# A change to a kernel

A Trainium2 kernel in Tile for eight cores. Each change is traced through the code before it is run; then its result is given, and at the end why.

## The inputs

From the reference program:

~~~python
kernel_name = 'mk_audio_tower_d2_tok_audfeat512_r4_1dc763'
~~~

The reference program's inputs, by name, type and shape, before any split over the cores:

~~~text
x: bfloat16 [64, 256, 64]
L0_tok_weight: bfloat16 [128, 192]
L0_tok_bias: bfloat16 [1, 128]
L0_attn_W_v: bfloat16 [128, 128]
L0_attn_W_theta: bfloat16 [128, 128]
L0_ffn_Wq: bfloat16 [1024, 128]
L0_ffn_bq: bfloat16 [1024]
L0_ffn_keys: bfloat16 [8, 2, 128, 64]
L0_ffn_w_down_embed: bfloat16 [16384, 128]
L0_ffn_w_up_embed: bfloat16 [16384, 128]
L1_attn_Wq: bfloat16 [128, 512]
L1_attn_Wk: bfloat16 [128, 512]
L1_attn_Wv: bfloat16 [128, 512]
L1_attn_Wo: bfloat16 [512, 128]
L1_attn_bo: bfloat16 [128]
L1_ffn_attn_w: bfloat16 [128, 1]
L1_ffn_attn_b: bfloat16 [1]
L1_ffn_gate_w: bfloat16 [128, 8]
L1_ffn_gate_b: bfloat16 [8]
L1_ffn_w1: bfloat16 [8, 128, 512]
L1_ffn_b1: bfloat16 [8, 512]
L1_ffn_w2: bfloat16 [8, 512, 128]
L1_ffn_b2: bfloat16 [8, 128]
~~~

## The kernel

This version passes the check below. Parts that the changes do not touch are left out, as marked.

~~~python
import numpy as np
import ml_dtypes
import concourse.bass as bass
import concourse.tile as tile
from concourse import mybir
BF = mybir.dt.bfloat16
F32 = mybir.dt.float32
I32 = mybir.dt.int32
U32 = mybir.dt.uint32
ALU = mybir.AluOpType
ACTF = mybir.ActivationFunctionType
AX = mybir.AxisListType
PSUM = bass.MemoryType.PSUM
DRAM = bass.MemoryType.DRAM
# ... lines 15 to 20 stand in the diff
    def __init__(self, tc, ins, outs):
        self.tc, self.nc, self.ins, self.outs = tc, tc.nc, ins, outs
    def const(self, arr, dt, name):
        nc = self.nc
        t = self.wp.tile(list(arr.shape), dt, name=name)
        src = nc.inline_tensor(arr, name="c_" + name)
        nc.scalar.dma_start(out=t[:], in_=src[tuple(slice(None) for _ in arr.shape)])
        return t
    def pin(self):
        self.nc.scalar.preload_act_table_set("natural_log_exp_and_others")
    def bankpair(self):
        return self.psX.tile([128, 2, 512], F32, name="px2")
    def bank(self, dt=F32):
        return self.psM.tile([128, 512 if dt == F32 else 1024], dt, name="pm")
    def scratch(self, dt=F32):
        return self.psX.tile([128, 1024 if dt == F32 else 2048], dt, name="px2")
    def bankc(self, dt=F32):
        return self.psC.tile([128, 512 if dt == F32 else 1024], dt, name="pc")
# ... lines 39 to 55 stand in the diff
        nc.vector.tensor_tensor(out=out[:, lo:hi], in0=xc[:, 0:n], in1=rs[:, 0:n], op=ALU.mult)
    def run(self):
        tc, nc, ins = self.tc, self.nc, self.ins
        from contextlib import ExitStack
        with ExitStack() as es:
            P = lambda **k: es.enter_context(tc.tile_pool(**k))
            T = dict(reuse_waits="tile")
            self.wp = P(name="w", bufs=1)
            self.dp = P(name="dram", bufs=1, space=DRAM)
            self.lp = P(name="lnp", bufs=2, **T)
            self.ip = P(name="gidx", bufs=1, **T)
            self.gp = P(name="g", bufs=4, **T)
            self.gt2 = P(name="g2", bufs=2, **T)
            with ExitStack() as ds:
# ... lines 70 to 77 stand in the diff
                    for _ in zip(self.front(0), self.front(1)):
# ... lines 79 to 107 stand in the diff
            if next(c, None) is not None:
                live.append(c)
        self.live = live
        if self.gchunks and self.gpos <= self.clock and not self.live:
            self.start_chunk()
# ... lines 113 to 117 left out
    def flush(self, n):
        while self.gchunks and self.gchunks[0][0] < n:
            self.clock = max(self.clock, self.gpos)
            self.step()
        while self.live:
# ... lines 123 to 155 stand in the diff
        self.identf = self.const(np.eye(128).astype(np.float32), F32, "identf")
        self.wdn, self.wu = [], self.pw.tile([128, 128, 128], BF, name="wu")
        wd = ins["L0_ffn_w_down_embed"].rearrange("(i j) d -> i j d", j=128)
        wu = ins["L0_ffn_w_up_embed"].rearrange("(i j) d -> i j d", j=128)
# ... lines 160 to 166 stand in the diff
        self.iota = self.pw.tile([128, 128, CP], BF, name="iota")
        nc.gpsimd.iota(self.iota[:], [[1, 128], [0, CP]], base=0, channel_multiplier=0, allow_small_or_imprecise_dtypes=True)
    def load_back(self):
        nc, ins, wp = self.nc, self.ins, self.bw
# ... lines 171 to 176 left out
        self.aw = []
        for k in "qkv":
            t = wp.tile([128, 512], BF, name="aw" + k)
# ... lines 180 to 183 left out
        self.wp, keep = wp, self.wp
# ... lines 185 to 189 left out
        self.wp = keep
# ... lines 191 to 203 left out
        pt = self.bank(BF)
# ... lines 205 to 213 left out
        nc.tensor.matmul(pa[:, 128:136], self.ones[0:1, 0:128], self.fgb[:], start=True, stop=True)
        self.gbb = wp.tile([128, 8], F32, name="gbb")
        nc.vector.tensor_copy(out=self.gbb[:], in_=pa[:, 128:136])
        self.xn1 = wp.tile([128, N], BF, name="xn1")
        self.xn2 = wp.tile([128, N], BF, name="xn2")
# ... lines 219 to 227 stand in the diff
        nc.tensor.transpose(pt[:, 256:384], self.wv0[:, 0, :], self.identb[:])
        nc.tensor.transpose(pt[:, 384:512], self.wv0[:, 1, :], self.identb[:])
        nc.vector.tensor_copy(out=self.wt1[:], in_=pt[:, 0:128])
        nc.vector.tensor_copy(out=self.wt2[:], in_=pt[0:64, 128:256])
# ... lines 232 to 242 stand in the diff
        for j in range(4):
# ... lines 244 to 251 stand in the diff
        nc.tensor.matmul(ph[:, 0:HALF], self.wt1[:], s1[:].rearrange("p b n -> p (b n)"), start=True, stop=False)
        nc.tensor.matmul(ph[:, 0:HALF], self.wt2[:], s2[:].rearrange("p b n -> p (b n)"), start=False, stop=False)
        nc.tensor.matmul(ph[:, 0:HALF], self.tb[:], self.ones[0:1, 0:HALF], start=False, stop=True)
        nc.vector.tensor_copy(out=h[:, lo:hi], in_=ph[:, 0:HALF])
# ... lines 256 to 262 stand in the diff
            nc.tensor.matmul(pv[0:S, j // 2, (j % 2) * 256:(j % 2) * 256 + 256], xn[:, b * S:b * S + S], self.wtv[:], start=True, stop=True)
        nc.scalar.copy(tv[:, 0:2, :], pv[0:S, 0, :].rearrange("p (a b) -> p a b", a=2))
        nc.vector.tensor_copy(out=tv[:, 2:4, :], in_=pv[0:S, 1, :].rearrange("p (a b) -> p a b", a=2))
        yield
# ... lines 267 to 273 stand in the diff
            b = hf * 4 + j
            o = po[:, j * S:j * S + S]
            nc.tensor.matmul(o, tv[:, j, 128:256], self.onesS[:], start=True, stop=False)
            nc.tensor.matmul(o, kv[:, j, :], xn[:, b * S:b * S + S], start=False, stop=True)
        nc.vector.tensor_tensor(out=h[:, lo:hi], in0=h[:, lo:hi], in1=po[:, 0:HALF], op=ALU.add)
        yield
        for _ in self.layernorm(h, q, lo, hi):
            yield
# ... lines 282 to 295 stand in the diff
        for g in range(2):
            pm = self.bankpair()
            for j in range(4):
                hh = g * 4 + j
# ... lines 300 to 305 left out
        for g in range(2):
# ... lines 307 to 312 left out
            nc.scalar.copy(bias[:, g * 4:g * 4 + 4, :, :], pm[0:1].rearrange("p c (a b) -> p a c b", a=4))
        self.M, self.bias = M, bias
    def build_tables(self):
        nc = self.nc
        tv = self.table[:, :].rearrange("(i j) (s d) -> i j s d", j=128, s=2)
# ... lines 318 to 333 stand in the diff
        bf = self.bias[:].rearrange("d h c e -> d (h c e)")
        v = sp.tile([128, 8, 2, 8], F32, name="v16")
        for j in range(4):
# ... lines 337 to 355 left out
        for (a0, na, nb, o) in ((0, 1, 8, 0), (1, 1, 4, 8), (2, 2, 2, 12), (4, 4, 1, 16)):
# ... lines 357 to 359 left out
            if na == 1:
                A = lambda t: t.to_broadcast([T, 8, nb])
# ... lines 362 to 380 left out
        code = self.ip.tile([128, 8, 8], I32, name="code%d" % n0)
# ... lines 382 to 384 left out
        self.code = code
    def soft(self, name, n):
        nc = self.nc
        ex = self.ip.tile([128, n, 8, 8], F32, name="ex" + name)
        nc.gpsimd.memset(ex[:], 0.0)
        return ex
    def softmax(self, ex, n):
        nc = self.nc
        nc.scalar.activation(out=ex[:], in_=ex[:], func=ACTF.Exp)
        es = self.sp.tile([128, n, 8], F32, name="es%d" % n)
        nc.vector.tensor_reduce(out=es[:], in_=ex[:], axis=AX.X, op=ALU.add)
        nc.vector.reciprocal(out=es[:], in_=es[:])
        wt = self.sp.tile([128, n, 64], BF, name="wt%d" % n)
        nc.vector.tensor_tensor(out=wt[:].rearrange("p r (h k) -> p r h k", h=8), in0=ex[:], in1=es[:].unsqueeze(3).to_broadcast([128, n, 8, 8]), op=ALU.mult)
        return wt
    def gather_idx(self, n0, T, code):
        nc, sp = self.nc, self.sp
        P = T // 2
        cw = sp.tile([128, 64], F32, name="cw")
        nc.vector.tensor_copy(out=cw[0:T, :].rearrange("p (h k) -> p h k", h=8), in_=code[0:T])
        pt = self.scratch()
        nc.tensor.transpose(pt[0:64, 0:T], cw[0:T, :], self.identf[0:T, 0:T])
        idx = self.ip.tile([128, 64], U32, name="idx%d" % n0)
        pv = pt[0:64, 0:T].rearrange("p (a t) -> p a t", t=2)
        for t in range(2):
            nc.vector.tensor_copy(out=idx[t * 64:t * 64 + 64, 0:P], in_=pv[:, :, t])
        return idx
    def gather_wm(self, n0, T, wt, idx):
        nc, sp = self.nc, self.sp
        P = T // 2
        wm = self.ip.tile([128, 64, 2], BF, name="wm%d" % n0)
        nc.vector.memset(wm[:], 0.0)
        pt = self.scratch(BF)
        nc.tensor.transpose(pt[0:64, 0:T], wt[0:T, :], self.identb[0:T, 0:T])
# ... lines 419 to 430 stand in the diff
        gt = self.gt2.tile([128, CH, 128], BF, name="gt")
        nc.scalar.copy(gt[:, 0:n, :], pg[:, 0:n * 128].rearrange("p (a b) -> p a b", b=128))
        yield 1
        pxo = self.bank()
        px, po = pxo[:, 0:2 * n], pxo[:, 32:32 + 2 * n]
        for j in range(n):
            nc.tensor.matmul(px[:, 2 * j:2 * j + 2], gt[:, j, :], self.q[:, n0 + 2 * j:n0 + 2 * j + 2], start=True, stop=True)
        ge = self.gt2.tile([128, 2 * CH], BF, name="ge")
        if self.in_back:
            x = self.gt2.tile([128, 2 * CH], F32, name="gex")
            u = self.gt2.tile([128, 2 * CH], F32, name="geu")
            x, u = x[:, 0:2 * n], u[:, 0:2 * n]
            nc.vector.tensor_copy(out=x, in_=px)
            nc.vector.tensor_tensor(out=u, in0=x, in1=x, op=ALU.mult)
            nc.vector.tensor_scalar(out=u, in0=u, scalar1=0.044715, scalar2=1.0, op0=ALU.mult, op1=ALU.add)
            nc.vector.tensor_tensor(out=u, in0=u, in1=x, op=ALU.mult)
            nc.scalar.activation(out=u, in_=u, func=ACTF.Exp, scale=-2.0 * float(np.sqrt(2.0 / np.pi)))
            nc.vector.tensor_scalar(out=u, in0=u, scalar1=1.0, scalar2=None, op0=ALU.add)
            nc.vector.reciprocal(out=u, in_=u)
            nc.vector.tensor_tensor(out=ge[:, 0:2 * n], in0=u, in1=x, op=ALU.mult)
        else:
            nc.scalar.activation(out=ge[:, 0:2 * n], in_=px, func=ACTF.Gelu_apprx_tanh)
        yield 1
        V = self.gt2.tile([128, 2 * CH], BF, name="V")
        nc.vector.tensor_tensor(out=V[:, 0:2 * n], in0=ge[:, 0:2 * n], in1=wm[:, c0:c0 + n, :].rearrange("p a t -> p (a t)"), op=ALU.mult)
# ... lines 456 to 463 stand in the diff
        ij = sp.tile([128, 2, 64], I32, name="ij")
        cf = code[0:T].rearrange("p h k -> p (h k)")
        nc.vector.tensor_scalar(out=ij[0:T, 0, :], in0=cf, scalar1=7, scalar2=None, op0=ALU.logical_shift_right)
# ... lines 467 to 473 stand in the diff
            pv = pt[k * 64:k * 64 + 64, 0:T].rearrange("p (a t) -> p a t", t=2)
            for t in range(2):
                nc.vector.tensor_copy(out=ijw[t * 64:t * 64 + 64, k, 0:P], in_=pv[:, :, t])
        return ijw
# ... lines 478 to 484 stand in the diff
            nc.vector.tensor_copy(out=ijw[t * 64:t * 64 + 64, 2, 0:P], in_=pv[:, :, t])
    def dense_x(self, n0, T, gx):
        nc = self.nc
        for j0 in range(0, 128, 8):
            ps = self.bankpair()
            for j in range(8):
                nc.tensor.matmul(ps[:, j // 4, (j % 4) * T:(j % 4 + 1) * T], self.wdT[:, j0 + j, :], self.q[:, n0:n0 + T], start=True, stop=True)
            nc.scalar.activation(out=gx[:, 0:T, j0:j0 + 8].rearrange("p n (a j) -> p a j n", a=2), in_=ps[:, :, 0:4 * T].rearrange("p a (j n) -> p a j n", n=T), func=ACTF.Gelu_apprx_tanh)
            yield 1
# ... lines 494 to 501 stand in the diff
        nc.vector.tensor_tensor(out=A[:, :, 0:cn], in0=io, in1=bc(0), op=ALU.is_equal)
        yield
        nc.vector.tensor_tensor(out=A[:, :, 0:cn], in0=A[:, :, 0:cn], in1=bc(2), op=ALU.mult)
        yield
        nc.vector.tensor_tensor(out=Bm[:, :, 0:cn], in0=io, in1=bc(1), op=ALU.is_equal)
    def g_matmul(self, k, c0, g0, n, AB):
        A, Bm = AB
        pg = self.bankpair()
        for j in range(n):
            for t in range(2):
                pr = slice(t * 64, t * 64 + 64)
                self.nc.tensor.matmul(pg[:, t, j * 128:(j + 1) * 128], A[pr, :, g0 + j], Bm[pr, :, g0 + j], start=True, stop=True)
        return pg
    def g_evac(self, pg, n, direct):
# ... lines 516 to 522 stand in the diff
        r0 = 2 * (c0 + g0)
        gv = self.gx[k][:, r0:r0 + 2 * n, :]
        if direct:
            gv = gv.rearrange("p (j t) e -> p j t e", t=2)
        self.nc.vector.tensor_tensor(out=gv, in0=src, in1=gv, op=ALU.mult)
    def up(self, k):
        nc = self.nc
        n0, T = DT[k]
        po = self.bankc()
        for j in range(128):
# ... lines 533 to 579 stand in the diff
                pass
            AB = {chunks[0]: self.AB}
            groups = []
# ... lines 583 to 590 stand in the diff
                    if oh is not None:
                        for _ in oh:
                            pass
                    oh = None
                    if ci + 1 < len(chunks):
# ... lines 596 to 602 stand in the diff
                prev = (src, k, c0, g0, n, direct)
                last = i + 1 == len(groups) or groups[i + 1][0] != ci
                if last and oh is not None:
                    for _ in oh:
                        pass
                    oh = None
                if i + 1 < len(groups):
                    nx = groups[i + 1]
# ... lines 611 to 633 stand in the diff
            for u in ups:
                for _ in u:
                    pass
# ... lines 637 to 680 stand in the diff
        ls = slice(l0, l0 + S)
        pqv = self.bankpair()
        nc.tensor.matmul(pqv[0:S, 0, :], xs, self.aw[0][:], start=True, stop=True)
        nc.tensor.matmul(pqv[0:S, 1, :], xs, self.aw[2][:], start=True, stop=True)
# ... lines 685 to 696 left out
        pt = self.bank(BF)
# ... lines 698 to 730 left out
        nc.scalar.copy(at[:, :, ls], pa[:, 0:344].rearrange("p (c n) -> p c n", c=4)[:, :, 0:S])
        yield 1
    def gate(self, b0, b1):
        nc, sp = self.nc, self.sp
# ... lines 735 to 742 stand in the diff
        gt = ps[0:S, 0, 128:128 + 8 * nb].rearrange("p (b e) -> p b e", e=8)
        for b in range(nb):
            xb = xn[:, lo + b * S:lo + b * S + S]
# ... lines 746 to 748 left out
        for b in range(nb):
            nc.tensor.matmul(gt[:, b, :], xn[:, lo + b * S:lo + b * S + S], self.fgw[:], start=True, stop=True)
        m = sp.tile([128, 1], F32, name="fm")
        nc.vector.tensor_reduce(out=m[0:PB], in_=a, axis=AX.X, op=ALU.max)
# ... lines 753 to 758 stand in the diff
        pt = self.bank()
# ... lines 760 to 765 stand in the diff
        z = z[:, 0:nb]
        gl = sp.tile([128, 4, 8], F32, name="fgl")
        gl = gl[:, 0:nb]
        bc = lambda ap: ap.to_broadcast([128, nb, 8])
# ... lines 770 to 775 stand in the diff
        ge = sp.tile([128, 4, 8], F32, name="fge")
# ... lines 777 to 793 stand in the diff
        n, nb = hi - lo, b1 - b0
# ... lines 795 to 801 stand in the diff
                hs = slice(lo + b * S, lo + b * S + S)
                nc.vector.scalar_tensor_tensor(out=self.h[:, hs], in0=eo[:, bs], scalar=self.gates[:, b0 + b, e:e + 1], in1=self.h[:, hs], op0=ALU.mult, op1=ALU.add)
        def first(e, c2):
            ps = self.bankpair()
            for a in range(2):
                c = c2 * 2 + a
                nc.tensor.matmul(ps[:, a, 0:n], self.w1[:, e, c * 128:(c + 1) * 128], xs, start=True, stop=True)
            return ps
        units = [(e, c2) for e in range(8) for c2 in range(2)]
# ... lines 811 to 817 stand in the diff
            for a in range(2):
                c = c2 * 2 + a
                nc.scalar.activation(out=ht[:, c, 0:n], in_=ps[:, a, 0:n], func=ACTF.Gelu, bias=self.b12[:, e * 4 + c:e * 4 + c + 1])
            if c2 == 0 and prev is not None:
                finish(*prev)
            if c2 == 1:
                p2 = self.bank()
                for c in range(4):
                    nc.tensor.matmul(p2[:, 0:n], self.w2[:, e * 4 + c, :], ht[:, c, 0:n], start=(c == 0), stop=(c == 3))
                prev = (e, p2)
# ... lines 828 to 834 stand in the diff
        for j in range(f):
            nc.tensor.transpose(pt[0:S, j * 128:(j + 1) * 128], hv[:, j, :], self.identb[:])
        mine = self.bw.tile([128, f * 128], BF, name="mine%d" % b0)
        every = self.bw.tile([128, 8, f * 128], BF, name="every%d" % b0)
# ... lines 839 to 841 left out
        with tc.collective(replica_groups=[list(range(8))], shared_outs=[every[:]], sems=1) as cc:
            (recv,) = cc.sems
            cc.remote_dma_broadcast_einops(every[:], mine[:], remote_sem=recv, repeat="R p f -> S p R f")
# ... lines 845 to 853 stand in the diff
~~~

## The check

Each version is built for the chip and then run in the instruction-level simulator with its race detector on. The run must end, and the outputs must be finite and agree with the reference within bounds. A version can fail by a data race, a semaphore race, a deadlock, NaN or inf, wrong values, a read of memory that it has not written, or a refusal by the build. The simulator fills memory that was never written with NaN and refuses most reads of bytes that still belong to an earlier tile. Tile gives a tile its slot at its first write; tiles of one tag take their slots in the order in which the code first writes them, while other ready work may be reordered; a deadlock over slots is found when the kernel is built.

## Change 1, to the kernel above

~~~diff
--- before.py
+++ after.py
@@ -15,6 +15,14 @@
 B, S, D = 8, 85, 128
 N = B * S
 HALF = 4 * S
+CP, CH = 12, 8
+DT = [(0, 106), (106, 106), (212, 106), (318, 108)]
+GT = [(425, 128), (552, 128)]
+DEND = 425
+GXB = 108 * 128 * 2
+GROUPS = [(0, 5), (5, 8)]
+GMAX = 5 * S
+TX = 108
 def input_shard_spec():
     return {"x": (("core_a", "core_b", "hbm"), None, None)}
 class K:
@@ -39,17 +47,17 @@
     def layernorm(self, h, out, lo, hi):
         nc = self.nc
         n = hi - lo
-        hb = self.lp.tile([128, HALF], BF, name="ln_hb")
+        hb = self.lp.tile([128, GMAX], BF, name="ln_hb")
         nc.scalar.copy(hb[:, 0:n], h[:, lo:hi])
         ps = self.bankpair()
         mp, vp = ps[:, 0, 0:n], ps[:, 1, 0:n]
         nc.tensor.matmul(mp, self.onesd[:], hb[:, 0:n], start=True, stop=True)
-        xc = self.lp.tile([128, HALF], F32, name="ln_xc")
+        xc = self.lp.tile([128, GMAX], F32, name="ln_xc")
         nc.vector.tensor_tensor(out=xc[:, 0:n], in0=h[:, lo:hi], in1=mp, op=ALU.subtract)
         yield
         nc.scalar.activation(out=hb[:, 0:n], in_=xc[:, 0:n], func=ACTF.Square)
         nc.tensor.matmul(vp, self.onesd[:], hb[:, 0:n], start=True, stop=True)
-        rs = self.lp.tile([128, HALF], F32, name="ln_rs")
+        rs = self.lp.tile([128, GMAX], F32, name="ln_rs")
         yield
         nc.scalar.activation(out=rs[:, 0:n], in_=vp, func=ACTF.Ln, bias=self.eps[:])
         nc.scalar.activation(out=rs[:, 0:n], in_=rs[:, 0:n], func=ACTF.Exp, scale=-0.5)
@@ -70,8 +78,9 @@
                 D = lambda **k: ds.enter_context(tc.tile_pool(**k))
                 self.pw = D(name="pw", bufs=1, **T)
                 self.sp = D(name="ps", bufs=2, **T)
-                with (tc.tile_pool(name="fw", bufs=1, **T) as self.fw, tc.tile_pool(name="fs", bufs=2, **T) as self.fs,
-                      tc.tile_pool(name="wdn", bufs=4, **T) as self.wdp, tc.tile_pool(name="il", bufs=3, **T) as self.ilp, ExitStack() as pst):
+                self.ap = D(name="arena", bufs=1, **T)
+                self.fo = 0
+                with ExitStack() as pst:
                     self.psum(pst, "f", 2, 2, 2)
                     self.setup()
                     self.front_weights()
@@ -79,29 +88,22 @@
                         pass
                     self.peer_weights()
                     self.build_tables()
-                self.gxp = D(name="gx", bufs=2, **T)
-                self.op = D(name="oh", bufs=2, **T)
                 with ExitStack() as pst:
                     self.psum(pst, "d", 3, 1, 1)
                     self.dense()
             with tc.tile_pool(name="bw", bufs=1, **T) as self.bw, tc.tile_pool(name="bs", bufs=4, **T) as self.sp, ExitStack() as pst:
-                self.psum(pst, "b", 2, 2, 2)
+                self.psum(pst, "b", 3, 2, 0)
                 self.load_back()
                 with tc.manual_schedule(engines={mybir.EngineType.PE, mybir.EngineType.Activation, mybir.EngineType.DVE}):
-                    (a0, a1), (b0, b1) = GROUPS
-                    self.drive(self.back(a0, a1))
-                    self.flush(N)
-                    for _ in self.experts(a0, a1):
-                        pass
-                    for _ in self.back(b0, b1):
-                        pass
-                    for _ in self.experts(b0, b1):
-                        pass
-    def drive(self, gen):
-        for cost in gen:
-            self.clock += cost
-            if cost:
-                self.step()
+                    self.back()
+    def fa(self, shape, dt, name):
+        size = int(np.prod(shape[1:])) * (2 if dt == BF else 4)
+        t = self.ap.tile(shape, dt, name=name, offset=self.fo)
+        self.fo += (size + 31) // 32 * 32
+        assert self.fo <= GXB
+        return t
+    def at(self, shape, dt, name, off):
+        return self.ap.tile(shape, dt, name=name, offset=off)
     def step(self):
         live = []
         for c in self.live:
@@ -123,33 +125,34 @@
             self.step()
     def psum(self, stack, tag, x, m, c):
         for n, b in (("psX", x), ("psM", m), ("psC", c)):
-            setattr(self, n, stack.enter_context(self.tc.tile_pool(name=n + tag, bufs=b, space=PSUM, reuse_waits="tile")))
+            if b:
+                setattr(self, n, stack.enter_context(self.tc.tile_pool(name=n + tag, bufs=b, space=PSUM, reuse_waits="tile")))
     def setup(self):
         tc, nc, ins, wp = self.tc, self.nc, self.ins, self.wp
         bf = ml_dtypes.bfloat16
         self.pin()
-        self.xt = [self.fw.tile([S, 4, 192], BF, name="xt%d" % k) for k in range(2)]
+        self.xt = [self.fa([S, 4, 192], BF, "xt%d" % k) for k in range(2)]
         for k in (1, 0):
             nc.sync.dma_start(out=self.xt[k][:], in_=ins["x"][4 * k:4 * k + 4, 0:255, :].rearrange("b (n t) d -> n b (t d)", t=3))
-        self.tw = self.fw.tile([128, 192], BF, name="tw")
+        self.tw = self.fa([128, 192], BF, "tw")
         nc.scalar.dma_start(out=self.tw[:], in_=ins["L0_tok_weight"][:, :])
         self.identb = self.const(np.eye(128).astype(bf), BF, "identb")
-        self.wv0 = self.fw.tile([128, 2, 128], BF, name="wv0")
+        self.wv0 = self.fa([128, 2, 128], BF, "wv0")
         nc.scalar.dma_start(out=self.wv0[:, 0, :], in_=ins["L0_attn_W_theta"][:, :])
         nc.scalar.dma_start(out=self.wv0[:, 1, :], in_=ins["L0_attn_W_v"][:, :])
-        self.tb = self.fw.tile([1, 128], BF, name="tb")
+        self.tb = self.fa([1, 128], BF, "tb")
         nc.scalar.dma_start(out=self.tb[:], in_=ins["L0_tok_bias"][:, :])
         self.onesd = wp.tile([128, 128], BF, name="onesd")
         nc.vector.memset(self.onesd[:], 1.0 / 128)
-        self.ones = wp.tile([128, HALF], BF, name="ones")
+        self.ones = wp.tile([128, GMAX], BF, name="ones")
         nc.vector.memset(self.ones[:], 1.0)
         self.eps = wp.tile([128, 1], F32, name="eps")
         nc.vector.memset(self.eps[:], 1e-5)
-        self.keys = self.fw.tile([128, 16, 64], BF, name="keys")
+        self.keys = self.fa([128, 16, 64], BF, "keys")
         nc.sync.dma_start(out=self.keys[:], in_=ins["L0_ffn_keys"].rearrange("h c e f -> e (h c) f"))
-        self.pwq = self.fw.tile([128, 8, 128], BF, name="pwq")
+        self.pwq = self.fa([128, 8, 128], BF, "pwq")
         nc.sync.dma_start(out=self.pwq[:], in_=ins["L0_ffn_Wq"].rearrange("(h p) d -> p h d", p=128))
-        self.pbq = self.fw.tile([8, 128], BF, name="pbq")
+        self.pbq = self.fa([8, 128], BF, "pbq")
         nc.scalar.dma_start(out=self.pbq[:], in_=ins["L0_ffn_bq"].rearrange("(h p) -> h p", p=128))
         self.codes = wp.tile([128, 128], I32, name="codes")
         nc.gpsimd.iota(self.codes[:], [[1, 128]], base=0, channel_multiplier=0)
@@ -160,7 +163,7 @@
         for c in range(8):
             js = slice(c * 16, c * 16 + 16)
             nc.sync.dma_start(out=self.wu[:, js, :], in_=wu[:, js, :])
-            t = self.wdp.tile([128, 16, 128], BF, name="wdn")
+            t = self.at([128, 16, 128], BF, "wdn%d" % c, GXB + 4096 * c)
             nc.sync.dma_start(out=t[:], in_=wd[:, js, :])
             self.wdn.append(t)
         self.table = self.dp.tile([16384, 256], BF, name="table")
@@ -219,9 +222,9 @@
         self.gates = wp.tile([128, 8, 8], F32, name="gates")
     def front_weights(self):
         nc = self.nc
-        self.wt1 = self.fw.tile([128, 128], BF, name="wt1")
-        self.wt2 = self.fw.tile([64, 128], BF, name="wt2")
-        self.wtv = self.fw.tile([128, 256], BF, name="wtv")
+        self.wt1 = self.fa([128, 128], BF, "wt1")
+        self.wt2 = self.fa([64, 128], BF, "wt2")
+        self.wtv = self.fa([128, 256], BF, "wtv")
         pt = self.bank(BF)
         nc.tensor.transpose(pt[:, 0:128], self.tw[:, 0:128], self.identb[:])
         nc.tensor.transpose(pt[0:64, 128:256], self.tw[:, 128:192], self.identb[:])
@@ -232,11 +235,11 @@
         nc.scalar.copy(self.wtv[:], pt[:, 256:512])
         self.h = self.wp.tile([128, N], F32, name="h")
         self.q = self.wp.tile([128, N], BF, name="q")
-        self.xn0 = self.fw.tile([128, N], BF, name="xn0")
-        self.onesS = self.fw.tile([S, S], BF, name="onesS")
+        self.xn0 = self.fa([128, N], BF, "xn0")
+        self.onesS = self.fa([S, S], BF, "onesS")
         nc.vector.memset(self.onesS[:], 1.0 / S)
     def front(self, hf):
-        nc, sp = self.nc, self.fs
+        nc = self.nc
         h, q, xn = self.h, self.q, self.xn0
         lo, hi = hf * HALF, hf * HALF + HALF
         p1, p2 = self.bank(BF), self.bankc(BF)
@@ -244,8 +247,8 @@
             nc.tensor.transpose(p1[:, j * 86:j * 86 + S], self.xt[hf][:, j, 0:128], self.identb[0:S, 0:S])
             nc.tensor.transpose(p2[0:64, j * 86:j * 86 + S], self.xt[hf][:, j, 128:192], self.identb[0:S, 0:S])
         yield
-        s1 = sp.tile([128, 4, S], BF, name="s1")
-        s2 = sp.tile([64, 4, S], BF, name="s2")
+        s1 = self.fa([128, 4, S], BF, "s1%d" % hf)
+        s2 = self.fa([64, 4, S], BF, "s2%d" % hf)
         nc.vector.tensor_copy(out=s1[:], in_=p1[:, 0:344].rearrange("p (b n) -> p b n", b=4)[:, :, 0:S])
         nc.scalar.copy(s2[:], p2[0:64, 0:344].rearrange("p (b n) -> p b n", b=4)[:, :, 0:S])
         ph = self.bank()
@@ -256,7 +259,7 @@
         yield
         for _ in self.layernorm(h, xn, lo, hi):
             yield
-        tv = sp.tile([S, 4, 256], BF, name="tv")
+        tv = self.fa([S, 4, 256], BF, "tv%d" % hf)
         pv = self.bankpair()
         for j in range(4):
             b = hf * 4 + j
@@ -267,7 +270,7 @@
         pk = self.bank()
         for j in range(4):
             nc.tensor.matmul(pk[:, j * 128:j * 128 + 128], tv[:, j, 0:128], tv[:, j, 128:256], start=True, stop=True)
-        kv = sp.tile([128, 4, 128], BF, name="kv")
+        kv = self.fa([128, 4, 128], BF, "kv%d" % hf)
         nc.scalar.mul(kv[:], pk[:].rearrange("p (a b) -> p a b", a=4), 1.0 / (S * float(np.sqrt(128.0))))
         po = self.bankc()
         for j in range(4):
@@ -282,14 +285,14 @@
         yield
     def peer_weights(self):
         nc, wp = self.nc, self.wp
-        kt = self.fw.tile([128, 8, 128], BF, name="kt")
+        kt = self.fa([128, 8, 128], BF, "kt")
         pt = self.bankc(BF)
         for hh in range(8):
             nc.tensor.transpose(pt[:, hh * 128:(hh + 1) * 128], self.keys[:, 2 * hh:2 * hh + 2, :].rearrange("e c f -> e (c f)"), self.identb[:])
         nc.vector.tensor_copy(out=kt[:], in_=pt[:].rearrange("p (a b) -> p a b", a=8))
         pb = self.bank(BF)
         nc.tensor.transpose(pb[:, 0:8], self.pbq[:], self.identb[0:8, 0:8])
-        bq = self.fw.tile([128, 8], BF, name="bqT")
+        bq = self.fa([128, 8], BF, "bqT")
         nc.vector.tensor_copy(out=bq[:], in_=pb[:, 0:8])
         M = self.pw.tile([128, 8, 2, 128], BF, name="M")
         bias = self.pw.tile([1, 8, 2, 128], BF, name="bias")
@@ -318,16 +321,16 @@
         self.wdT = self.pw.tile([128, 128, 128], BF, name="wdT")
         for c in range(8):
             js = slice(c * 16, c * 16 + 16)
-            il = self.ilp.tile([128, 16, 2, 128], BF, name="il")
+            il = self.at([128, 16, 2, 128], BF, "il%d" % (c % 2), GXB + 32768 + 8192 * (c % 2))
             nc.vector.tensor_copy(out=il[:, :, 0, :], in_=self.wdn[c][:])
             nc.vector.tensor_copy(out=il[:, :, 1, :], in_=self.wu[:, js, :])
             nc.gpsimd.dma_start(out=tv[:, js, :, :], in_=il[:])
-            for k in range(2):
-                pt = self.bankc(BF)
-                for j in range(8):
-                    nc.tensor.transpose(pt[:, j * 128:(j + 1) * 128], self.wdn[c][:, k * 8 + j, :], self.identb[:])
-                dst = self.wdT[:, c * 16 + k * 8:c * 16 + k * 8 + 8, :]
-                nc.scalar.copy(dst, pt[:].rearrange("p (a b) -> p a b", b=128))
+    def wdt_unit(self, c):
+        nc = self.nc
+        pt = self.scratch(BF)
+        for j in range(16):
+            nc.tensor.transpose(pt[:, j * 128:(j + 1) * 128], self.wdn[c][:, j, :], self.identb[:])
+        nc.scalar.copy(self.wdT[:, c * 16:c * 16 + 16, :], pt[:].rearrange("p (a b) -> p a b", b=128))
     def route(self, n0, T, ex):
         nc, sp = self.nc, self.sp
         Mf = self.M[:].rearrange("d h c e -> d (h c e)")
@@ -419,12 +422,18 @@
         pv = pt[0:64, 0:T].rearrange("p (a t) -> p a t", t=2)
         for t in range(2):
             nc.vector.tensor_copy(out=wm[t * 64:t * 64 + 64, 0:P, t], in_=pv[:, :, t])
-        return [(n0 + 2 * c0, min(CH, P - c0), idx, wm, c0) for c0 in range(0, P, CH)]
-    def gather_chunk(self, n0, n, idx, wm, c0):
+        skip = 1 if n0 == GT[1][0] else 0
+        return [(n0 + 2 * c0, min(CH, P - c0), idx, wm, c0, skip if c0 == 0 else 0) for c0 in range(0, P, CH)]
+    def gather_chunk(self, n0, n, idx, wm, c0, skip):
         nc = self.nc
         g = self.gp.tile([128, CH, 256], BF, name="g")
         for j in range(n):
-            nc.gpsimd.indirect_dma_start(out=g[:, j, :], out_offset=None, in_=self.table[:, :], in_offset=bass.IndirectOffsetOnAxis(ap=idx[:, c0 + j:c0 + j + 1], axis=0))
+            off = bass.IndirectOffsetOnAxis(ap=idx[:, c0 + j:c0 + j + 1], axis=0)
+            if n0 == GT[0][0]:
+                nc.gpsimd.indirect_dma_start(out=g[:, j, 0:128], out_offset=None, in_=self.ins["L0_ffn_w_down_embed"][:, :], in_offset=off)
+                nc.gpsimd.indirect_dma_start(out=g[:, j, 128:256], out_offset=None, in_=self.ins["L0_ffn_w_up_embed"][:, :], in_offset=off)
+            else:
+                nc.gpsimd.indirect_dma_start(out=g[:, j, :], out_offset=None, in_=self.table[:, :], in_offset=off)
         pg = self.bank(BF)
         for j in range(n):
             nc.tensor.transpose(pg[:, j * 128:(j + 1) * 128], g[:, j, 0:128], self.identb[:])
@@ -456,8 +465,8 @@
         yield 1
         for j in range(n):
             nc.tensor.matmul(po[:, 2 * j:2 * j + 2], g[:, j, 128:256], V[:, 2 * j:2 * j + 2], start=True, stop=True)
-        hv = self.h[:, n0:n0 + 2 * n]
-        nc.vector.tensor_tensor(out=hv, in0=hv, in1=po, op=ALU.add)
+        hv = self.h[:, n0 + skip:n0 + 2 * n]
+        nc.vector.tensor_tensor(out=hv, in0=hv, in1=po[:, skip:], op=ALU.add)
     def dense_ij(self, n0, T, code):
         nc, sp = self.nc, self.sp
         P = T // 2
@@ -467,7 +476,7 @@
         nc.vector.tensor_scalar(out=ij[0:T, 1, :], in0=cf, scalar1=127, scalar2=None, op0=ALU.bitwise_and)
         cw = sp.tile([128, 2, 64], BF, name="cwb")
         nc.vector.tensor_copy(out=cw[0:T], in_=ij[0:T])
-        pt = self.bank(BF)
+        pt = self.scratch(BF)
         nc.tensor.transpose(pt[:, 0:T], cw[0:T].rearrange("p a b -> p (a b)"), self.identb[0:T, 0:T])
         ijw = self.ip.tile([128, 3, 64], BF, name="ijw%d" % n0)
         for k in range(2):
@@ -478,7 +487,7 @@
     def dense_w(self, T, wt, ijw):
         nc = self.nc
         P = T // 2
-        pt = self.bank(BF)
+        pt = self.scratch(BF)
         nc.tensor.transpose(pt[0:64, 0:T], wt[0:T, :], self.identb[0:T, 0:T])
         pv = pt[0:64, 0:T].rearrange("p (a t) -> p a t", t=2)
         for t in range(2):
@@ -494,8 +503,10 @@
     def onehot(self, k, c0):
         nc = self.nc
         cn = min(CP, DT[k][1] // 2 - c0)
-        A = self.op.tile([128, 128, CP], BF, name="ohA")
-        Bm = self.op.tile([128, 128, CP], BF, name="ohB")
+        u = self.nu % 2
+        self.nu += 1
+        A = self.at([128, 128, CP], BF, "ohA%d" % u, 2 * GXB + 3072 * u)
+        Bm = self.at([128, 128, CP], BF, "ohB%d" % u, 2 * GXB + 6144 + 3072 * u)
         bc = lambda m: self.ijw[k][:, m, c0:c0 + cn].unsqueeze(1).to_broadcast([128, 128, cn])
         io = self.iota[:, :, 0:cn]
         self.AB = A, Bm
@@ -516,7 +527,8 @@
         src = pg[:, :, 0:n * 128].rearrange("p t (j e) -> p j t e", e=128)
         if direct:
             return src
-        gs = self.op.tile([128, 8, 128], BF, name="gs")
+        self.ng = (self.ng + 1) % 3
+        gs = self.at([128, 8, 128], BF, "gs%d" % self.ng, 2 * GXB + 12288 + 2048 * self.ng)
         self.nc.scalar.copy(gs[:, 0:2 * n, :].rearrange("p (j t) e -> p j t e", t=2), src)
         return gs[:, 0:2 * n, :]
     def g_apply(self, src, k, c0, g0, n, direct):
@@ -533,47 +545,64 @@
             nc.tensor.matmul(po[:, 0:T], self.wu[:, j, :], self.gx[k][:, 0:T, j], start=(j == 0), stop=(j == 127))
             if j % 8 == 7:
                 yield 1
-        nc.vector.tensor_tensor(out=self.h[:, n0:n0 + T], in0=self.h[:, n0:n0 + T], in1=po[:, 0:T], op=ALU.add)
+        m = min(T, DEND - n0)
+        nc.vector.tensor_tensor(out=self.h[:, n0:n0 + m], in0=self.h[:, n0:n0 + m], in1=po[:, 0:m], op=ALU.add)
     def late_routes(self):
-        ex = self.soft("l", 2)
-        idx = []
-        for m, t in enumerate(GT[1:]):
-            yield from self.route(*t, ex[:, m])
-            idx.append(self.gather_idx(*t, self.code))
+        ex = self.soft("l", 3)
+        yield from self.route(*GT[1], ex[:, 0])
+        idx = self.gather_idx(*GT[1], self.code)
+        yield 1
+        for m in (2, 3):
+            yield from self.route(*DT[m], ex[:, m - 1])
+            self.ijw.append(self.dense_ij(*DT[m], self.code))
             yield 1
-        wt = self.softmax(ex, 2)
-        yield 1
-        for m, t in enumerate(GT[1:]):
-            self.gchunks += self.gather_wm(*t, wt[:, m, :], idx[m])
+        wt = self.softmax(ex, 3)
+        yield 1
+        self.gchunks += self.gather_wm(*GT[1], wt[:, 0, :], idx)
+        yield 1
+        for m in (2, 3):
+            self.dense_w(DT[m][1], wt[:, m - 1, :], self.ijw[m])
             yield 1
     def dense(self):
         nc, tc = self.nc, self.tc
+        E = mybir.EngineType
         self.in_back = False
         self.gchunks, self.live = [], []
-        self.clock, self.gpos = 0.0, 0.0
-        self.gx = gx = [self.gxp.tile([128, 114, 128], BF, name="gx") for _ in DT[:2]]
-        xg = [self.dense_x(*DT[k], gx[k]) for k in range(2)]
-        def xs(k, n):
-            for _ in range(n):
-                next(xg[k], None)
-        ex = self.soft("e", 4)
-        for _ in self.route(*GT[0], ex[:, 3]):
-            pass
-        idx = self.gather_idx(*GT[0], self.code)
+        self.clock = self.gpos = 0.0
+        self.nu = self.ng = 0
+        ex = self.soft("e", 3)
         ijw = self.ijw = []
-        for k, t in enumerate(DT):
-            for _ in self.route(*t, ex[:, k]):
-                xs(0, 1)
-            ijw.append(self.dense_ij(*t, self.code))
-        wt = self.softmax(ex, 4)
-        self.dense_w(DT[0][1], wt[:, 0, :], ijw[0])
-        self.gchunks += self.gather_wm(*GT[0], wt[:, 3, :], idx)
-        for k in (1, 2):
-            self.dense_w(DT[k][1], wt[:, k, :], ijw[k])
-        xs(0, 16)
-        xs(1, 16)
+        gx = self.gx = [None] * 4
+        gx[0] = gx[2] = self.at([128, TX, 128], BF, "gx0", 0)
+        xg = self.dense_x(*DT[0], gx[0])
+        def xunits():
+            for c in range(8):
+                self.wdt_unit(c)
+                yield
+                if c:
+                    for _ in range(2):
+                        next(xg)
+                        yield
+        xu = xunits()
+        with tc.manual_schedule(engines={E.PE}):
+            for _ in self.route(*GT[0], ex[:, 2]):
+                pass
+            idx = self.gather_idx(*GT[0], self.code)
+            for k in range(2):
+                for _ in self.route(*DT[k], ex[:, k]):
+                    next(xu, None)
+                    next(xu, None)
+                ijw.append(self.dense_ij(*DT[k], self.code))
+            for _ in xu:
+                pass
+            wt = self.softmax(ex, 3)
+            for k in range(2):
+                self.dense_w(DT[k][1], wt[:, k, :], ijw[k])
+            self.gchunks += self.gather_wm(*GT[0], wt[:, 2, :], idx)
+            for _ in xg:
+                pass
+        gx[1] = gx[3] = self.at([128, TX, 128], BF, "gx1", GXB)
         late = self.late_routes()
-        E = mybir.EngineType
         with tc.manual_schedule(engines={E.PE, E.Activation, E.DVE}):
             chunks = [(k, c0) for k, t in enumerate(DT) for c0 in range(0, t[1] // 2, CP)]
             for _ in self.onehot(*chunks[0]):
@@ -583,8 +612,9 @@
             for ci, (k, c0) in enumerate(chunks):
                 cn = min(CP, DT[k][1] // 2 - c0)
                 groups += [(ci, k, c0, g0, min(4, cn - g0)) for g0 in range(0, cn, 4)]
-            oh, ohk = None, None
-            ups, x2, prev = [], None, None
+            per = [sum(1 for g in groups if g[1] == k) for k in range(len(DT))]
+            oh, ohk, prev = None, None, None
+            ups, x2, done, pos = [], self.dense_x(*DT[1], gx[1]), 0, 0
             pg = self.g_matmul(*groups[0][1:], AB[chunks[0]])
             for i, (ci, k, c0, g0, n) in enumerate(groups):
                 if g0 == 0:
@@ -596,7 +626,7 @@
                         oh, ohk = self.onehot(*chunks[ci + 1]), chunks[ci + 1]
                         next(oh)
                         AB[ohk] = self.AB
-                direct = x2 is not None and i % 3 == 2
+                direct = late is None and x2 is not None and i % 3 == 2
                 src = self.g_evac(pg, n, direct)
                 if prev is not None:
                     self.g_apply(*prev)
@@ -611,23 +641,24 @@
                     pg = self.g_matmul(*nx[1:], AB[chunks[nx[0]]])
                 if oh is not None:
                     next(oh, None)
-                for _ in range(2 if i % 15 == 14 else 1):
+                pos += 1
+                while done < 16 and done < (16 * pos + per[k] - 1) // per[k]:
+                    done += 1
                     if ups and next(ups[0], None) is None:
                         ups.pop(0)
                     if x2 is not None:
                         next(x2, None)
                 if i + 1 == len(groups) or groups[i + 1][1] != k:
                     self.g_apply(*prev)
-                    prev = None
+                    prev, done, pos = None, 0, 0
                     for u in ups:
                         for _ in u:
                             pass
                     ups = [self.up(k)]
-                    x2 = None
-                    if k == 0:
-                        gx.append(gx[0])
-                        x2 = self.dense_x(*DT[2], gx[0])
-                if next(late, None) is not None:
+                    x2 = self.dense_x(*DT[k + 2], gx[k + 2]) if k + 2 < len(DT) else None
+                if late is not None:
+                    if next(late, None) is None:
+                        late = None
                     self.clock += 1.0
                 self.clock += 1.75
                 self.step()
@@ -637,44 +668,74 @@
             while self.live:
                 self.live = [c for c in self.live if next(c, None) is not None]
         self.in_back = True
-    def back(self, b0, b1):
+    def back(self):
+        (a0, a1), (b0, b1) = GROUPS
+        self.pin()
+        eka, ata = self.attn_bufs(0)
+        ekb, atb = self.attn_bufs(1)
+        for _ in self.attn_pre(a0, a1, eka):
+            self.clock += 1.2
+            self.step()
+        todo = [(b, a0, eka, ata) for b in range(a0, a1)]
+        live, side, tick, stage = [], [], 0, 0
+        while True:
+            if tick % 2 == 0 and todo:
+                b, g0, ek, at = todo.pop(0)
+                live.append([0, b, self.attn_seq(b * S, (b - g0) * S, ek, at)])
+            for e in sorted(live, key=lambda e: (1, 4, 6, 7, 2, 3, 5, 0).index(e[0])):
+                next(e[2])
+                e[0] += 1
+            live = [e for e in live if e[0] < 8]
+            side = [g for g in side if next(g, None) is not None]
+            tick += 1
+            self.clock += 1.3
+            self.step()
+            if stage == 0 and not todo:
+                self.flush(N)
+                side.append(self.attn_pre(b0, b1, ekb))
+                stage = 1
+            elif stage == 1 and not side and not live:
+                todo = [(b, b0, ekb, atb) for b in range(b0, b1)]
+                side.append(self.attn_post(a0, a1, ata))
+                stage = 2
+            elif stage == 2 and not todo and not live and not side:
+                break
+        for _ in self.attn_post(b0, b1, atb):
+            pass
+        for g0, g1 in GROUPS:
+            for _ in self.experts(g0, g1):
+                pass
+    def attn_bufs(self, k):
+        return [self.bw.tile([128, 4, GMAX], BF, name="%s%d" % (n, k)) for n in ("ek", "at")]
+    def attn_pre(self, b0, b1, ek):
         nc = self.nc
         lo, hi = b0 * S, b1 * S
-        n, nb = hi - lo, b1 - b0
-        xn = self.xn1
-        self.pin()
-        for _ in self.layernorm(self.h, xn, lo, hi):
+        n = hi - lo
+        for _ in self.layernorm(self.h, self.xn1, lo, hi):
             pass
-        yield 3.0
-        ek = self.sp.tile([128, 4, HALF], BF, name="ek")
-        at = self.sp.tile([128, 4, HALF], BF, name="at")
+        yield 1
         for c2 in range(2):
             pk = self.bankpair()
             for a in range(2):
                 c = 2 * c2 + a
-                nc.tensor.matmul(pk[:, a, 0:n], self.aw[1][:, c * 128:(c + 1) * 128], xn[:, lo:hi], start=True, stop=True)
+                nc.tensor.matmul(pk[:, a, 0:n], self.aw[1][:, c * 128:(c + 1) * 128], self.xn1[:, lo:hi], start=True, stop=True)
             nc.scalar.activation(out=ek[:, 2 * c2:2 * c2 + 2, 0:n], in_=pk[:, :, 0:n], func=ACTF.Exp)
-        todo = list(range(b0, b1))
-        live = []
-        tick = 0
-        while todo or live:
-            if tick % 2 == 0 and todo:
-                c = todo.pop(0)
-                live.append([0, self.attn_seq(c * S, c * S - lo, ek, at)])
-            for e in sorted(live, key=lambda e: (1, 4, 6, 7, 2, 3, 5, 0).index(e[0])):
-                next(e[1])
-                e[0] += 1
-            live = [e for e in live if e[0] < 8]
-            tick += 1
-            yield 1.3
-        po = self.bankc()
+            yield 1
+    def attn_post(self, b0, b1, at):
+        nc = self.nc
+        lo, hi = b0 * S, b1 * S
+        n = hi - lo
+        po = self.bank()
         for c in range(4):
             nc.tensor.matmul(po[:, 0:n], self.awo[:, c, :], at[:, c, 0:n], start=(c == 0), stop=False)
         nc.tensor.matmul(po[:, 0:n], self.abo[:], self.ones[0:1, 0:n], start=False, stop=True)
         nc.vector.tensor_tensor(out=self.h[:, lo:hi], in0=po[:, 0:n], in1=self.h[:, lo:hi], op=ALU.add)
-        yield 1.0
-        self.gate(b0, b1)
-        yield 8.0
+        yield 1
+        for _ in self.layernorm(self.h, self.xn2, lo, hi):
+            pass
+        yield 1
+        for g0 in range(b0, b1, 3):
+            yield from self.gate(g0, min(g0 + 3, b1))
     def attn_seq(self, c0, l0, ek, at):
         nc, sp = self.nc, self.sp
         xs = self.xn1[:, c0:c0 + S]
@@ -735,8 +796,6 @@
         lo, hi = b0 * S, b1 * S
         n, nb = hi - lo, b1 - b0
         xn = self.xn2
-        for _ in self.layernorm(self.h, xn, lo, hi):
-            pass
         PB = 32 * nb
         ps = self.bankpair()
         a, lg = ps[0:PB, 0, 0:S], ps[:, 1, 0:9 * nb].rearrange("p (b e) -> p b e", e=9)
@@ -753,6 +812,7 @@
         nc.vector.tensor_scalar(out=m[0:PB], in0=m[0:PB], scalar1=-1.0, scalar2=None, op0=ALU.mult)
         ea = sp.tile([128, S], F32, name="fea")
         nc.scalar.activation(out=ea[0:PB], in_=a, func=ACTF.Exp, bias=m[0:PB])
+        yield 1
         gs = sp.tile([S, 4, 9], F32, name="gsm")
         nc.vector.memset(gs[:], 1.0)
         nc.vector.tensor_copy(out=gs[:, 0:nb, 0:8], in_=gt)
@@ -760,6 +820,7 @@
         nc.tensor.transpose(pt[0:S, 0:PB], ea[0:PB], self.identf[0:PB, 0:PB])
         aT = sp.tile([S, 4, 128], F32, name="faT")
         nc.vector.tensor_copy(out=aT[:, 0:nb], in_=pt[0:S, 0:PB].rearrange("p (b k) -> p b k", k=32)[:, :, 0:1].to_broadcast([S, nb, 128]))
+        yield 1
         for b in range(nb):
             nc.tensor.matmul(lg[:, b, :], aT[:, b, :], gs[:, b, :], start=True, stop=True)
         z = sp.tile([128, 4], F32, name="fz")
@@ -770,6 +831,7 @@
         nc.vector.reciprocal(out=z.unsqueeze(2), in_=lg[:, :, 8:9])
         nc.vector.tensor_tensor(out=gl, in0=lg[:, :, 0:8], in1=bc(z.unsqueeze(2)), op=ALU.mult)
         nc.vector.tensor_tensor(out=gl, in0=gl, in1=self.gbb[:].unsqueeze(1).to_broadcast([128, nb, 8]), op=ALU.add)
+        yield 1
         t8 = sp.tile([128, 4, 8], F32, name="t8")
         for b in range(nb):
             nc.vector.max(out=t8[:, b, :], in_=gl[:, b, :])
@@ -777,17 +839,20 @@
         ge = ge[:, 0:nb]
         nc.vector.tensor_tensor(out=ge, in0=gl, in1=bc(t8[:, 0:nb, 0:1]), op=ALU.subtract)
         nc.scalar.activation(out=ge, in_=ge, func=ACTF.Exp)
+        yield 1
         mk = sp.tile([128, 4, 8], F32, name="mk")
         mk = mk[:, 0:nb]
         nc.vector.tensor_tensor(out=mk, in0=gl, in1=bc(t8[:, 0:nb, 1:2]), op=ALU.is_ge)
         nc.vector.tensor_tensor(out=mk, in0=ge, in1=mk, op=ALU.mult)
         nc.vector.tensor_reduce(out=z, in_=ge, axis=AX.X, op=ALU.add)
+        yield 1
         z2 = sp.tile([128, 4], F32, name="fz2")
         z2 = z2[:, 0:nb]
         nc.vector.tensor_reduce(out=z2, in_=mk, axis=AX.X, op=ALU.add)
         nc.vector.scalar_tensor_tensor(out=z, in0=z, scalar=1e-9, in1=z2, op0=ALU.mult, op1=ALU.add)
         nc.vector.reciprocal(out=z, in_=z)
         nc.vector.tensor_tensor(out=self.gates[:, b0:b1, :], in0=mk, in1=bc(z.unsqueeze(2)), op=ALU.mult)
+        yield 1
     def experts(self, b0, b1):
         nc, sp = self.nc, self.sp
         lo, hi = b0 * S, b1 * S
@@ -795,7 +860,7 @@
         xs = self.xn2[:, lo:hi]
         prev = None
         def finish(e, p2):
-            eo = sp.tile([128, HALF], F32, name="eo")
+            eo = sp.tile([128, GMAX], F32, name="eo")
             nc.scalar.activation(out=eo[:, 0:n], in_=p2[:, 0:n], func=ACTF.Gelu, bias=self.b12[:, 32 + e:33 + e])
             for b in range(nb):
                 bs = slice(b * S, b * S + S)
@@ -811,7 +876,7 @@
         pend = first(*units[0])
         for u, (e, c2) in enumerate(units):
             if c2 == 0:
-                ht = sp.tile([128, 4, HALF], BF, name="ht")
+                ht = sp.tile([128, 4, GMAX], BF, name="ht")
             ps = pend
             if u + 1 < 16:
                 pend = first(*units[u + 1])
@@ -828,7 +893,7 @@
                 yield
         finish(*prev)
         f = n // S
-        hb = sp.tile([128, HALF], BF, name="hb")
+        hb = sp.tile([128, GMAX], BF, name="hb")
         nc.vector.tensor_copy(out=hb[:, 0:n], in_=self.h[:, lo:hi])
         pt = self.bank(BF)
         hv = hb[:, 0:n].rearrange("d (p f) -> d f p", f=f)
@@ -845,9 +910,5 @@
             cc.wait_inc(recv, 16, acquire=[every[:]])
         ov = self.outs[0].rearrange("(r b) n d -> r (b n d)", r=8)[:, lo * 128:hi * 128].rearrange("r (p f) -> p r f", p=S)
         nc.sync.dma_start(out=ov, in_=every[0:S])
-CP, CH = 12, 8
-DT = [(0, 114), (114, 114), (228, 112)]
-GT = [(340, 114), (454, 114), (568, 112)]
-GROUPS = [(0, 4), (4, 8)]
 def kernel(tc, ins, outs):
     K(tc, ins, outs).run()
~~~

### Trace

1. The diff in order.
- Constants: `DT` becomes 106, 106, 106, 108 tokens, `GT` (425,128) and (552,128), `GROUPS` five and three sequences.
- `layernorm`, `ones`, `eo`, `ht`, `hb`: width `GMAX` = 425.
- `run`: one `arena` pool with explicit offsets replaces fw, fs, wdn, il, gx and oh; back PSUM becomes 3, 2, 0.
- `setup`, `front`, `peer_weights`: tiles through `fa`. `wdn`, `il`, one-hots, `gs` and `gx` go through `at`.
- `wdt_unit` takes over the transposes into `wdT`.
- Gather: `skip`, and direct gathers from the two embeddings.
- `dense_ij`, `dense_w`: `scratch` in place of `bank`.
- `up` clips at `DEND`; `late_routes` and `dense` are re-paced.
- `back` is split into `attn_pre` and `attn_post`; `gate` yields.

2. Does `fa` stay under `GXB` = 108·128·2 = 27648? xt 3072, tw 384, wv0 512, tb 256, keys 2048, pwq 2048, pbq 256 give 8576. wt1 256, wt2 256, wtv 512, xn0 1376, onesS 192 give 11168. s1 and s2 for two halves 2816, tv 4096, kv 2048, kt 2048, bqT 32 give 22208. `assert self.fo <= GXB` holds.

3. Arena layout: gx0 0..27648; wdn0..7 27648..60416; il0 60416..68608; il1 to 76800; gx1 27648..55296; ohA 55296..61440; ohB to 67584; gs to 73728. So gx0 covers the front tiles, gx1 covers wdn0 to wdn6, and one-hots and gs cover wdn6, wdn7 and il. Readers of the front tiles are all emitted in `front` and `peer_weights`, before `dense_x`. The wdn readers are `wdt_unit(0..7)`, finished by `for _ in xu: pass`, and gx1 is made after that. il is read by the table DMAs, emitted in `build_tables`. No old tile needs an instruction behind its successor's first write, so these overlaps make no cycle; ordering is Tile's.

4. SBUF: the arena is 76800 bytes against old gx plus oh of 58368 + 16384 = 74752. Growth is small. PSUM banks: 2·3+2 = 8 in back, 6+1+1 in dense. Both fit.

5. Is `wdT` written before `dense_x` reads it? `xunits` transposes c = 0, then c = 1 followed by two units reading j 0..15. After c = 7 the units reach j = 111, and `for _ in xg` does 112..127. Written first throughout. `scratch(BF)` has 2048 elements, so 16 transposes of 128 fit, none crossing a bank.

6. Token coverage: DT ends at 426, and `m = min(T, DEND - n0)` gives 107 for the last, so dense adds 0..424. GT[0] adds 425..552, GT[1] 552..679 with `skip` 1 on its first chunk. Token 552 is added once. `gather_chunk` compares the chunk's `n0` with 425, so only the first chunk uses the embeddings; the others use the table, which holds the same rows. Both are right.

7. Shared gx: gx[2] is gx[0]. At the end of k = 0, `up(0)` and `dense_x(DT[2], gx[0])` start. Each turn does `next(ups[0])`, reading j 0..7, then `next(x2)`, writing j 0..7. The reader stays ahead. Pacing: `per[k]` is 14 (53 pairs: four chunks of 3 groups and one of 2; 54 likewise). At pos 1 the limit is (16+13)//14 = 2, at pos 7 it is 8, at pos 14 it is 16. All sixteen x2 units are therefore out before the next k applies. For k = 1, gx[1] is filled during k = 0. The final add of `up` runs in the drain `for u in ups`, so the single psC slot is free for the next.

8. Is `ijw[2]` complete before `onehot` of k = 2? That one-hot starts at i = 26, where the last chunk of k = 1 begins, after 26 calls of `next(late)`. Its first part needs `ijw[2]` row 0; its second, in the same turn through `next(oh, None)`, reads `bc(2)`, written by `dense_w(DT[2])`. With R yields per `route`, that `dense_w` lies in call 3R+6. It must be at most 26, hence R ≤ 6. The yields of `route` are in left-out lines. The pairing of 4R calls against 22 units of `xu` fits an R near 5 or 6, though that does not prove it. For a larger R the read would hit unwritten bytes. This stays open.

9. PSUM slots in the loop: with `late` active `direct` is false, so pg is evacuated in its turn; x2 and `scratch` are transient; three px2 slots leave one for `route` to hold. `dense_w` no longer competes for the single pm slot with the gather's held `pxo`.

10. Back: `attn_pre` of group a needs h 0..424, which dense finishes. `self.flush(N)` precedes `attn_pre` of group b, closing the read of 425..679. Stage 2 begins only with `not side and not live`, so `ata` is whole before `attn_post`. `attn_post` changes h of group a while group b uses xn1, ek1 and at1.

11. Does `gate` now deadlock? It holds `ps` over two yields while sequences run. Attention alone ran with two px2 slots; three leave one for `gate` or for the layernorm of `attn_post`. By then the gather is flushed, so its `pxo` is gone, and `po` and `pt` are short-lived pm tiles. That fits with slots taken from the free pool.

12. Is `psC` used in back? `attn_post` now uses `bank`, and the printed `load_back`, `gate` and `experts` use bank or bankpair. The origin of `pa` is left out in two places.

13. Gate widths: groups 0–3, 3–5, 5–8 give PB 96, 64, 96. `lg` has at most 27 columns, and all of `gates` is written before `experts`.

14. Experts: n = 425 fits a 512-column bank, the requirement the Trainium skill's PSUM page puts on one matmul output. The final transposes use 5·128 = 640 of 1024 BF columns. Output rows of 640 elements times 85 equal 425·128.

15. Weighing: every printed access closes except the pacing of `late` in step 8, the riskiest new read, whose count rests on unseen yields that the surrounding pacing makes plausible. Closing line for the arena: `for _ in xu: pass` before gx1. The forecast is a pass, with an unwritten read of `ijw[2]` as the likeliest failure.

Verdict before the run: it passes the check (chance of passing: 69 in 100).

### Result

The version passed the check.

## Why change 1 passed

A near version deadlocked:

~~~text
concourse.bass_interp.DeadlockException: Deadlock detected!
Tile g_2789 (needed by I-2792, InstDMACopy from kernel.py::436) is waiting for a slot of tag 'g' (without tag= or offset=, a tile's tag is its name) of pool 'g' (bufs=4); all of that tag's slots are held by g_2089, g_2306, g_2473, g_2620.
Tile pm_2233 (needed by I-2234, InstMatmult from kernel.py::480) is waiting for a slot of tag 'pm' (without tag= or offset=, a tile's tag is its name) of pool 'psMd' (bufs=1); all of that tag's slots are held by pm_2170.
If the tiles on a line above must be live at the same time, raise bufs= for their tag or give some of them another tag.
[cut]
~~~

From that version to this one:

~~~diff
--- before.py
+++ after.py
@@ -477,5 +477,5 @@
         cw = sp.tile([128, 2, 64], BF, name="cwb")
         nc.vector.tensor_copy(out=cw[0:T], in_=ij[0:T])
-        pt = self.bank(BF)
+        pt = self.scratch(BF)
         nc.tensor.transpose(pt[:, 0:T], cw[0:T].rearrange("p a b -> p (a b)"), self.identb[0:T, 0:T])
         ijw = self.ip.tile([128, 3, 64], BF, name="ijw%d" % n0)
@@ -488,5 +488,5 @@
         nc = self.nc
         P = T // 2
-        pt = self.bank(BF)
+        pt = self.scratch(BF)
         nc.tensor.transpose(pt[0:64, 0:T], wt[0:T, :], self.identb[0:T, 0:T])
         pv = pt[0:64, 0:T].rearrange("p (a t) -> p a t", t=2)
~~~

The place closest to breaking was the one `pm` slot of the dense phase: `self.psum(pst, "d", 3, 1, 1)` gives `psM` one buffer. `gather_chunk` takes `pxo = self.bank()` and keeps it over two `yield 1` lines, until the `po` matmuls and the add into `h`. `late_routes` now runs `dense_ij` and `dense_w` for `DT[2]` and `DT[3]` between those steps, and `manual_schedule` holds PE to program order.

In the near version the transpose in `dense_ij` asked for a second `pm` tile. I-2234 waited for pm_2233 while pm_2170, likely a chunk's `pxo`, held the slot. The `po` matmuls that release it stand behind I-2234 on PE. The line on g_2789 fits as a consequence: each chunk's last matmuls read `g`, so the four `g` tiles stayed held.

`pt = self.scratch(BF)` moves both transposes to `px2`, with three slots and prompt DVE reads. `direct = late is None and ...` keeps `g_evac` from holding another one while late routes run. The rule, from the code and the message: in a fixed PE order, a tile must not need a slot whose release lies later on that queue.

The earlier kernel called `dense_ij` and `dense_w` before any gather chunk started and outside `manual_schedule`; its late routes, in the printed lines (those of `route` are partly left out), took only `scratch`.

On a chip. No chip run of this version is shown, and a pass in the simulator leaves that open.

The trace in hindsight. The forecast was right. Step 9 decided it, with "no longer competes for the single pm slot with the gather's held pxo". It credits only `dense_w`; the instruction that the message names is the transpose in `dense_ij`, which no step followed. Step 15 then ranked the pacing of `late` as the riskiest read, above this slot. Step 3 names too few readers: `front_weights` also reads `tw` and `wv0`, and `build_tables` also reads the `wdn` tiles. Both are emitted before `dense_x`, so the step's conclusion holds. The recounted `fa` total 22208, 14 groups per `k`, call 3R+6 and the bound R ≤ 6 all stand. Step 8 rested on left-out yields of `route`; the pass settles that `ijw[2]` is written before it is read. Step 12 rested on left-out lines for `pa`; the pass settles that no absent `psC` pool is used.

To carry over. When a helper moves into a loop where another generator holds a PSUM tile over yields, under a fixed PE order, check each PSUM tag it takes: a one-buffer tag whose release lies later on that queue deadlocks the build.
